# A change to a kernel

A Trainium2 kernel in raw Bass. Each change is traced through the code before it is run; then its result is given, and at the end why.

## The inputs

From the reference program:

~~~python
kernel_name = 'mk_macaron_d1_jaxref_r4_939477'
_drawn_inputs = setup_inputs
def setup_inputs(seed: int=0):
    np.random.seed(seed)
    _w = jnp.asarray
    def _L0_attn_setup():
        import jax, jax.numpy as jnp
        import numpy as np
        B, N, D, H = (2, 512, 256, 8)
        DH = D // H
        key = jax.random.key(seed)
        k0, k1, k2 = jax.random.split(key, 3)
        s = 1.0 / np.sqrt(D).astype(np.float32)
        return {'x': jax.random.normal(k0, (B, N, D), dtype=jnp.float32), 'w_qkv': jax.random.normal(k1, (3 * D, D), dtype=jnp.float32) * s, 'b_qkv': jnp.zeros((3 * D,), dtype=jnp.float32), 'w_o': jax.random.normal(k2, (D, D), dtype=jnp.float32) * s, 'b_o': jnp.zeros((D,), dtype=jnp.float32)}
    _L0_attn_in = _L0_attn_setup()
    def _L0_ffn_setup():
        import jax, jax.numpy as jnp
        import numpy as np
        from functools import partial
        HEADS = 16
        EPS = 1e-12
        def _l2_normalize(z):
            n = jnp.linalg.norm(z, axis=-1, keepdims=True)
            return z / jnp.maximum(n, EPS)
        key = jax.random.key(seed)
        kx, kq, kk, kv, ko, kf = jax.random.split(key, 6)
        B, S, D, L = (2, 512, 256, 256)
        scale = 0.02
        return {'x': jax.random.normal(kx, (B, S, D), dtype=jnp.float32), 'Wq': jax.random.normal(kq, (D, L), dtype=jnp.float32) * scale, 'Wk': jax.random.normal(kk, (D, L), dtype=jnp.float32) * scale, 'Wv': jax.random.normal(kv, (D, L), dtype=jnp.float32) * scale, 'Wo': jax.random.normal(ko, (L, D), dtype=jnp.float32) * scale, 'Wff': jax.random.normal(kf, (D, D), dtype=jnp.float32) * scale}
    _L0_ffn_in = _L0_ffn_setup()
    _d = {'L0_attn_x': _L0_attn_in['x'], 'L0_attn_w_qkv': _L0_attn_in['w_qkv'], 'L0_attn_b_qkv': _L0_attn_in['b_qkv'], 'L0_attn_w_o': _L0_attn_in['w_o'], 'L0_attn_b_o': _L0_attn_in['b_o'], 'L0_ffn_Wq': _L0_ffn_in['Wq'], 'L0_ffn_Wk': _L0_ffn_in['Wk'], 'L0_ffn_Wv': _L0_ffn_in['Wv'], 'L0_ffn_Wo': _L0_ffn_in['Wo'], 'L0_ffn_Wff': _L0_ffn_in['Wff']}
    _x0 = _d['L0_attn_x']
    _d['L0_attn_x'] = jax.random.normal(jax.random.fold_in(jax.random.key(seed), 1), (8, 1024, 256), dtype=_x0.dtype)
    del _x0
    return _d
def setup_inputs(seed=0):
    import zlib
    import numpy as np
    out = dict(_drawn_inputs(seed))
    spreads = {'L0_attn_b_qkv': (0.0, 0.1), 'L0_attn_b_o': (0.0, 0.8)}
    factors = {'L0_ffn_Wq': 8.0, 'L0_ffn_Wk': 8.0}
    for name, (base, spread) in spreads.items():
        noise = np.random.default_rng([zlib.crc32(name.encode()), seed]).standard_normal(out[name].shape)
        drawn = base * np.exp(spread * noise) if base else spread * noise
        out[name] = jnp.asarray(drawn.astype(out[name].dtype))
    for name, factor in factors.items():
        out[name] = (out[name] * factor).astype(out[name].dtype)
    return out
~~~

## The kernel

This version passes the check below. Parts that the changes do not touch are left out, as marked.

~~~python
import concourse.bass as bass
from concourse import mybir
from contextlib import ExitStack
def build_macaron(nc, x_in, w_qkv, b_qkv, w_o, b_o, Wq, Wk, Wv, Wo, Wff, out):
    f32, bf16 = mybir.dt.float32, mybir.dt.bfloat16
    ALU, ACT, AX = mybir.AluOpType, mybir.ActivationFunctionType, mybir.AxisListType
    B, N, D = x_in.shape
    P = 128
    DC = D // P
    NT = N // P
    BANK = 512
    NB = N // BANK
    FH, FD = 16, D // 16
    AH = 8
    QUARTERS = 4
    HQ = FH // QUARTERS
    TILES = FH * NT
    GROUPS = TILES // HQ
    QT = TILES // QUARTERS
    QG = GROUPS // QUARTERS
    HALVES = 2
    EG = 3
    NM = 8
    SLOTS = 3
    PHASES = 2 * B
    LINEAR = B + 1
    LN_EPS, NORM_EPS2 = 1e-5, 1e-24
    SCORE_SCALE = float(D) ** -0.5
    TERMS = [(0, 0), (0, 1), (1, 0), (1, 1), (0, 2), (2, 0), (1, 2), (2, 1)]
    STACK = 16 * len(TERMS) * HQ
    assert len(TERMS) * FD == P
    xs = nc.dram_tensor("x_slots", (3 * B, N, D), f32, kind="Internal").ap()
    def tokens(rows):
        return rows.rearrange("(t p) d -> p t d", p=P)
    def phase_steps(tiles, prep, post, linear):
        at = {}
        def put(tile, *step):
            at.setdefault(tile, []).append(step)
        if post:
            for t in range(NT):
                put(2 + 3 * t, "u", t)
            put(26, "u_floor")
            put(26, "u_norm")
            put(29, "w_floor")
            put(29, "w_norm")
            put(33, "gelu")
            for k in range(2):
                put(35 + 2 * k, "x1", k)
            if linear:
                for t in range(NT):
                    put(37 + t, "ln2_stats", t)
                put(46, "ln2_aggr")
                put(47, "ln2_rstd")
                for t in range(NT):
                    put(50 + t, "xn2", t)
                put(60, "gram", 0)
                put(64, "gram", 1)
                put(67, "xt2", 0)
                put(70, "T")
                put(73, "xt2", 1)
                put(77, "VK")
                put(84, "G")
                put(91, "H")
                for k in range(4):
                    put(94 + k, "xbias", k)
                for k in range(4):
                    put(100 + 3 * k, "y", k)
        if prep:
            for t in range(NT):
                put(6 + 2 * t, "ln_stats", t)
            put(22, "ln_aggr")
            put(23, "ln_rstd")
            for t in range(NT):
                put(26 + t, "xn", t)
            for dh in range(DC):
                put(36 + 3 * dh, "xt", dh)
            for i in range(4):
                put(42 + 3 * i, "qk", i)
            for k in range(4):
                put(54 + 3 * k, "v", k)
            for i in range(4, 8):
                put(112 + 3 * (i - 4), "qk", i)
        if not tiles:
            order = []
            for t in sorted(at):
                order += at[t]
            if prep:
                order.sort(key=lambda s: s[0] == "v")
            return order
        order = [("v_swap",)]
        for t in range(TILES):
            order += at.get(t, [])
            order.append(("tile", t))
            if t % HQ == 1 and t > HQ:
                order.append(("recip", t // HQ - 1))
            if t % HQ == 1 and t >= 2 * HQ:
                order.append(("av", t // HQ - 2, 0))
            if t % HQ == 3 and t >= 2 * HQ:
                order.append(("av", t // HQ - 2, 1))
            if t == TILES // 2 + 7:
                order.append(("z", 0))
        order.append(("recip", GROUPS - 1))
        for g in (GROUPS - 2, GROUPS - 1):
            for n in range(NB):
                order.append(("av", g, n))
        order.append(("z", 1))
        return order
    PSUM_STEPS = {"tile", "u", "gram", "xt2", "T", "VK", "G", "H", "y", "xt", "qk", "v"}
    PER = {"tile": TILES, "u": NT, "gram": DC, "xt2": DC, "T": 1, "VK": 1, "G": 1, "H": 1, "y": 4,
           "xt": DC, "qk": 8, "v": 4}
    prologue = phase_steps(False, True, False, False)
    linear_body = phase_steps(True, True, True, True)
    plain_body = phase_steps(True, True, True, False)
    epilogue = phase_steps(False, False, True, False)
    ctx = ExitStack()
    with ctx:
        def sb(name, shape, dt=f32):
            return ctx.enter_context(nc.sbuf_tensor(name, shape, dt))
        def sem(name):
            return ctx.enter_context(nc.semaphore(name))
# ... lines 121 to 134 left out
        E = sb("exp_ring", [P, EG * HQ, N])
        stack = [sb(f"kq_stack{i}", [P, 2, HQ, N], bf16) for i in range(2)]
        parts = [sb(f"kq_parts{h}", [P, 6, N], bf16) for h in range(HALVES)]
        qstage = sb("kq_stage", [P, 2, BANK])
        resid = sb("kq_rest", [P, BANK])
        vnext = sb("v_next", [P, NT, D])
        vcur = sb("v_now", [P, NT, D])
        vsc = [sb(f"v_scaled{a}", [P, EG, HQ, 2 * FD]) for a in range(2)]
        negmax = sb("neg_max", [P, NM])
        sums = sb("exp_sums", [P, EG, HQ])
        rsum = sb("exp_rsums", [P, EG, HQ])
        zT = sb("o_T", [P, HALVES, N])
        xp = sb("x_prep", [P, NT, D])
        xr = sb("x_post", [P, NT, D])
        XT = sb("xn_T", [P, DC, N])
# ... lines 150 to 162 left out
        S = sb("gram_then_vk", [P, DC, D + 1])
        VK = S
        T = sb("t_then_g", [P, DC, D])
        G = T
        H = sb("h", [P, DC, D])
        rrow = sb("r_row", [1, 2 * D])
        biasw = sb("bias_wide", [P, D])
        ring = ctx.enter_context(nc.psum_tensor("ring", [P, SLOTS, NB, BANK], f32))
        O = ctx.enter_context(nc.psum_tensor("o_acc", [P, NB, BANK], f32))
# ... lines 172 to 180 left out
        x_stored = sem("x_stored")
        out_stored = sem("out_stored")
        stacked = [sem(f"stacked{i}") for i in range(2)]
        const_ready = sem("const_ready")
        const_dve = sem("const_dve")
        setup_pe = sem("setup_pe")
        setup_act = sem("setup_act")
        filled = {k: sem(f"filled_{k}") for k in sorted(PSUM_STEPS)}
        max_ready = sem("max_ready")
        exp_done = sem("exp_done")
        rsum_ready = sem("rsum_ready")
        vsc_ready = sem("vsc_ready")
        av_done = sem("av_done")
        v_swapped = sem("v_swapped")
        z_act = sem("z_act")
        u_act = sem("u_act")
        w_sq = sem("w_sq")
# ... lines 198 to 205 left out
        ln_stats = sem("ln_stats")
        ln_aggr = sem("ln_aggr")
        rstd_ready = sem("rstd_ready")
        xn_ready = sem("xn_ready")
        xt_act = sem("xt_act")
        qk_act = sem("qk_act")
        split_step = sem("split_step")
        v_act = sem("v_act")
        ln2_stats = sem("ln2_stats")
        ln2_aggr = sem("ln2_aggr")
        rstd2_ready = sem("rstd2_ready")
        xn2_ready = sem("xn2_ready")
        xt2_act = sem("xt2_act")
        gram_act = sem("gram_act")
# ... lines 220 to 224 left out
        xbias_done = sem("xbias_done")
        y_dve = sem("y_dve")
        FREED = {"tile": [exp_done], "u": [w_sq], "gram": [gram_act], "xt2": [xt2_act],
                 "T": [T_act], "VK": [VK_dve], "G": [G_act], "H": [H_act, bias_dve],
                 "y": [y_dve], "xt": [xt_act], "qk": [qk_act], "v": [v_act]}
        START = 1
        COUNT_FROM_START = [*filled.values(), *dict.fromkeys(s for k in FREED for s in FREED[k]),
                            x_stored, out_stored, av_done, z_act, vsc_ready, xbias_done]
        PREP = {"xt", "qk", "v"}
        def index(step):
            return step[1] if len(step) > 1 else 0
        def before(p, kind):
            return (p + 1) * PER[kind] if kind in PREP else p * PER[kind]
        def slots_of(steps):
            found, n, had = {}, 0, {}
            for s in steps:
                if s[0] in PSUM_STEPS:
                    found[s] = (n % SLOTS, had.get(n % SLOTS))
                    had[n % SLOTS] = s
                    n += 1
            return found
        def sections(engine, part):
            part(prologue, -1, True)
            with engine.Fori(0, LINEAR) as p:
                part(linear_body, p, True)
            with engine.Fori(LINEAR, PHASES) as p:
                part(plain_body, p, False)
            part(epilogue, PHASES, False)
        block = ctx.enter_context(nc.Block())
        @block.sync
        def _(sp):
# ... lines 256 to 271 left out
            def stack_quarter(q, split=None):
                half, a = q // 2, q % 2
                for t, (kp, qp) in enumerate(TERMS):
                    for c in range(HQ):
                        rows = FD * (2 * c + a)
                        if split is not None and (t, c) == (len(TERMS) - 1, HQ - 1):
                            sp.wait_ge(split_step, split)
                        sp.dma_start(stack[q % 2][FD * t:FD * (t + 1), :, c, :],
                                     parts[half][rows:rows + FD, kp:qp + 4:3 + qp - kp, :]
                                     ).then_inc(stacked[q % 2], 16)
            sp.wait_ge(split_step, 16)
            stack_quarter(0)
            def phase(p, linear):
                if linear:
                    sp.wait_ge(x_stored, START + p * 16)
                    sp.wait_ge(x_copied, 32)
                    sp.dma_start(xr[:], tokens(xs[(p + PHASES - 1) % PHASES])).then_inc(xr_loaded, 16)
                else:
                    sp.wait_ge(x_stored, START + LINEAR * 16)
                    sp.wait_ge(out_stored, START + (p - LINEAR) * 16)
                    sp.dma_start(xr[:], tokens(xs[p - 1])).then_inc(xr_loaded, 16)
                sp.wait_ge(filled["y"], START + (p if linear else LINEAR) * 4)
                sp.wait_ge(filled["xt"], START + (p + 1) * DC)
                sp.dma_start(xp[:], tokens(xs[(p + 1) % PHASES])).then_inc(xp_loaded, 16)
                for q in (1, 2, 3):
                    sp.wait_ge(filled["tile"], START + p * TILES + QT * (q - 1))
                    stack_quarter(q, {1: (p + 1) * 32, 3: (p + 1) * 32 + 16}.get(q))
                sp.wait_ge(filled["tile"], START + p * TILES + QT * (QUARTERS - 1))
                stack_quarter(0)
                if linear:
                    sp.wait_ge(y_dve, START + (p + 1) * 4)
                    sp.dma_start(tokens(xs[(p + PHASES - 1) % PHASES + B]), xr[:]).then_inc(x_stored, 16)
                else:
                    sp.wait_ge(x1_done, (p + 1) * 2)
                    sp.dma_start(tokens(out[p - LINEAR]), xr[:]).then_inc(out_stored, 16)
# ... lines 307 to 319 left out
        def _(pool):
# ... lines 321 to 326 left out
            for a in range(2):
                nc.gpsimd.memset(vsc[a][:], 0.0).then_inc(const_ready, 1)
            pool.wait_ge(const_ready, 6)
            def part(steps, p, linear):
                for step in steps:
                    kind, i = step[0], index(step)
                    if kind == "ln_rstd":
                        pool.wait_ge(var_ready, p + 2)
                        nc.gpsimd.tensor_tensor(rstd[:], rstd[:], half_neg[:], ALU.pow).then_inc(rstd_ready, 1)
                    elif kind == "ln2_rstd":
                        pool.wait_ge(var2_ready, p + 1)
                        nc.gpsimd.tensor_tensor(rstd2[:], rstd2[:], half_neg[:], ALU.pow).then_inc(rstd2_ready, 1)
                    elif kind == "qk":
                        half, m, n = i // 4, (i // 2) % 2, i % 2
                        piece, rest = qstage[:, i % 2, :], resid[:]
                        zeros = zero[:, 0:1].to_broadcast([P, BANK])
                        def to(k):
                            return parts[half][:, 3 * m + k, n * BANK:(n + 1) * BANK]
                        at = (p + 1) * 32 + i * 4
                        pool.wait_ge(qk_act, START + (p + 1) * PER["qk"] + i + 1)
                        if i % 4 == 0 and not isinstance(p, int):
                            for s in stacked:
                                pool.wait_ge(s, p * 2 * STACK + (half + 1) * STACK)
                        nc.gpsimd.tensor_tensor(to(0), piece, zeros, ALU.add).then_inc(split_step, 1)
                        pool.wait_ge(split_step, at + 1)
                        nc.gpsimd.tensor_tensor(rest, piece, to(0), ALU.subtract).then_inc(split_step, 1)
# ... lines 353 to 357 left out
                    elif kind == "recip":
# ... lines 359 to 361 left out
                        pool.wait_ge(v_swapped, p + 1)
                        pool.wait_ge(rsum_ready, p * GROUPS + g + 1)
                        if g >= EG:
                            pool.wait_ge(av_done, START + p * GROUPS + g - EG + 1)
                        else:
                            pool.wait_ge(av_done, START + p * GROUPS)
# ... lines 368 to 395 left out
        def _(act):
# ... lines 397 to 405 left out
            def part(steps, p, linear):
                slot = slots_of(steps)
                for step in steps:
                    kind, i = step[0], index(step)
                    if kind in filled and kind != "y" and kind != "VK":
                        act.wait_ge(filled[kind], START + before(p, kind) + i + 1)
                        ps = ring[:, slot[step][0], :, :]
                    if kind == "tile":
                        g, c = i // HQ, i % HQ
                        act.wait_ge(max_ready, p * TILES + i + 1)
                        if c == 0:
                            if g >= EG:
                                act.wait_ge(av_done, START + p * GROUPS + g - EG + 1)
                            else:
                                act.wait_ge(av_done, START + p * GROUPS)
                        nc.scalar.activation(E[:, (g % EG) * HQ + c, :].rearrange("p (b n) -> p b n", b=NB),
                                             ps, ACT.Exp, bias=negmax[:, i % NM:i % NM + 1], scale=1.0,
                                             accum_out=sums[:, g % EG, c:c + 1]).then_inc(exp_done, 1)
                    elif kind == "z":
                        act.wait_ge(av_done, START + p * GROUPS + (i + 1) * GROUPS // 2)
                        act.wait_ge(filled["u"], START + (p + 1) * NT)
                        nc.scalar.copy(zT[:, i, :].rearrange("p (b n) -> p b n", b=NB), O[:]).then_inc(z_act, 1)
# ... lines 428 to 445 left out
                    elif kind == "qk":
                        if not isinstance(p, int) or i >= 2:
                            act.wait_ge(split_step, (p + 1) * 32 + 4 * (i - 1))
                        nc.scalar.activation(qstage[:, i % 2, :], ps[:, 0, :], ACT.Copy,
                                             scale=SCORE_SCALE if (i // 2) % 2 else 1.0).then_inc(qk_act, 1)
                    elif kind == "v":
                        act.wait_ge(v_swapped, p + 1)
                        nc.scalar.copy(vnext[:, 2 * i:2 * i + 2, :],
                                       ps[:, 0, :].rearrange("p (a n) -> p a n", a=2)).then_inc(v_act, 1)
                    elif kind == "gram":
                        act.wait_ge(filled["G"], START + p)
# ... lines 457 to 468 left out
        def _(dve):
            dve.wait_ge(const_ready, 6)
            nc.vector.tensor_reduce(mask[:], ident[:].rearrange("p (k j) -> p j k", j=AH),
                                    axis=AX.X, op=ALU.add).then_inc(const_dve, 1)
            nc.vector.memset(zT[:], 0.0).then_inc(const_dve, 1)
            nc.vector.memset(wb[:, :, D:D + 1], 1.0).then_inc(const_dve, 1)
            dve.wait_ge(w_loaded, 11 * 16)
            nc.vector.memset(nbrow[:, 0:D], 0.0).then_inc(const_dve, 1)
            for ec in range(DC):
# ... lines 478 to 483 left out
            def part(steps, p, linear):
                slot = slots_of(steps)
                for step in steps:
                    kind, i = step[0], index(step)
                    if kind in ("tile", "u", "VK", "H", "y"):
                        dve.wait_ge(filled[kind], START + before(p, kind) + i + 1)
                        ps = ring[:, slot[step][0], :, :]
                    if kind == "tile":
                        nc.vector.tensor_reduce(negmax[:, i % NM:i % NM + 1], ps, axis=AX.XY, op=ALU.max,
                                                negate=True).then_inc(max_ready, 1)
                    elif kind == "v_swap":
                        dve.wait_ge(v_act, START + (p + 1) * PER["v"])
                        dve.wait_ge(vsc_ready, START + p * GROUPS)
                        nc.vector.tensor_copy(vcur[:], vnext[:]).then_inc(v_swapped, 1)
                    elif kind == "recip":
                        dve.wait_ge(exp_done, START + p * TILES + HQ * (i + 1))
                        nc.vector.reciprocal(rsum[:, i % EG, :], sums[:, i % EG, :]).then_inc(rsum_ready, 1)
                    elif kind == "u":
                        dve.wait_ge(filled["xt2"], START + p * DC if linear else LINEAR * DC)
# ... lines 503 to 533 left out
                    elif kind == "ln2_rstd":
                        dve.wait_ge(ln2_aggr, (p + 1) * NT)
                        nc.vector.tensor_scalar(rstd2[:], mv2[:, :, 1], LN_EPS, None, ALU.add).then_inc(var2_ready, 1)
                    elif kind == "u_floor":
                        dve.wait_ge(u_act, (p + 1) * NT)
                        nc.vector.tensor_scalar(ssu[:], ssu[:], NORM_EPS2, None, ALU.max).then_inc(u_floored, 1)
                    elif kind == "w_floor":
                        dve.wait_ge(norm_step, p * 5 + 3)
                        nc.vector.tensor_scalar(ssw[:], ssw[:], NORM_EPS2, None, ALU.max).then_inc(w_floored, 1)
                    elif kind == "xn2":
# ... lines 544 to 563 left out
        def _(pe):
            mm = nc.tensor.matmul
            pe.wait_ge(const_ready, 6)
            pe.wait_ge(w_loaded, 11 * 16)
            for lc in range(DC):
                for mc in range(DC):
# ... lines 570 to 572 left out
            for ic in range(2 * DC):
                for dc in range(DC):
                    last = nc.tensor.transpose(ring[:, 1, dc, ic * P:(ic + 1) * P],
                                               kv_rows[:, ic, dc * P:(dc + 1) * P], ident[:])
            last.then_inc(setup_pe, 1)
            pe.wait_ge(const_dve, 8)
            for ec in range(DC):
# ... lines 580 to 588 left out
            last.then_inc(setup_pe, 1)
            pe.wait_ge(setup_act, 4)
            def part(steps, p, linear):
                slot = slots_of(steps)
                if not (isinstance(p, int) and p < 0):
                    pe.wait_ge(exp_done, START + p * TILES)
                    pe.wait_ge(v_act, START + (p + 1) * PER["v"])
                for step in steps:
                    kind, i = step[0], index(step)
                    if kind in PSUM_STEPS:
                        where, had = slot[step]
                        ps = ring[:, where, :, :]
                        if had is not None:
                            done = before(p, had[0]) + index(had) + 1
                            for s in FREED[had[0]]:
                                pe.wait_ge(s, START + done * (2 if s in (T_act, VK_dve) else 1))
                    if kind == "tile":
                        q, j, c = i // QT, (i % QT) // HQ, i % HQ
# ... lines 607 to 613 left out
                    elif kind == "av":
# ... lines 615 to 617 left out
                        if n == 0:
                            pe.wait_ge(vsc_ready, START + p * GROUPS + g + 1)
                            if a == 0 and j == 0:
                                pe.wait_ge(z_act, START + p * HALVES + half)
# ... lines 622 to 627 left out
                    elif kind == "u":
                        pe.wait_ge(z_act, START + p * HALVES)
# ... lines 630 to 646 left out
                    elif kind == "qk":
                        half, m, n = i // 4, (i // 2) % 2, i % 2
                        col = (D if m == 0 else 0) + half * P
                        pe.wait_ge(xt_act, START + (p + 2) * DC)
# ... lines 651 to 654 left out
                    elif kind == "v":
                        pe.wait_ge(xt_act, START + (p + 2) * DC)
# ... lines 657 to 718 left out
_INS = ['L0_attn_x', 'L0_attn_w_qkv', 'L0_attn_b_qkv', 'L0_attn_w_o', 'L0_attn_b_o', 'L0_ffn_Wq',
        'L0_ffn_Wk', 'L0_ffn_Wv', 'L0_ffn_Wo', 'L0_ffn_Wff']
_OUTS = [((8, 1024, 256), 'float32')]
def kernel(**inputs):
# ... lines 723 to 728 left out
    for name in _INS:
        a = _np.ascontiguousarray(inputs[name])
        arrays[f"in_{name}"] = a
        args.append(nc.dram_tensor(f"in_{name}", a.shape, _mybir.dt.from_np(a.dtype), kind="ExternalInput").ap())
    for i, (shape, dtype) in enumerate(_OUTS):
        dt = _mybir.dt.from_np(_np.dtype(dtype))
        args.append(nc.dram_tensor(f"out_{i}", shape, dt, kind="ExternalOutput").ap())
# ... lines 736 to 739 left out
~~~

## The check

Each version is built for the chip and then run in the instruction-level simulator with its race detector on. The run must end, and the outputs must be finite and agree with the reference within bounds. A version can fail by a data race, a semaphore race, a deadlock, NaN or inf, wrong values, a read of memory that it has not written, or a refusal by the build. The simulator fills memory that was never written with NaN and refuses most reads of bytes that still belong to an earlier tile. The race detector takes semaphore waits and drains, with what follows from them, as order. Queue order serves between TensorE's matmuls and transposes, except in the row-tile case below; on another engine it does not order a compute instruction's write after an earlier compute instruction's read, whatever the distance. It also counts as data races, when nothing orders them, two engines on one PSUM bank and 32-partition quadrant, reads included; two matmuls from different row tiles of one tiling mode into one bank and quadrant; and two Pool instructions in which different Q7 cores both read or both write the same 16 partitions, the cores being counted from each operand's start partition. A wait on an engine's compute instruction covers its earlier compute instructions. Most reads of SBUF or PSUM bytes last written under another tensor's name are refused, padding included.

## Change 1, to the kernel above

~~~diff
--- before.py
+++ after.py
@@ -19,8 +19,8 @@
     QT = TILES // QUARTERS
     QG = GROUPS // QUARTERS
     HALVES = 2
-    EG = 3
-    NM = 8
+    EG = 4
+    NM = EG * HQ
     SLOTS = 3
     PHASES = 2 * B
     LINEAR = B + 1
@@ -32,86 +32,73 @@
     xs = nc.dram_tensor("x_slots", (3 * B, N, D), f32, kind="Internal").ap()
     def tokens(rows):
         return rows.rearrange("(t p) d -> p t d", p=P)
-    def phase_steps(tiles, prep, post, linear):
-        at = {}
-        def put(tile, *step):
-            at.setdefault(tile, []).append(step)
+    def section_steps(tiles, prep, post, linear):
+        placed = []
+        def put(place, *step):
+            placed.append((place % TILES, len(placed), step))
+        for g in range(GROUPS):
+            if tiles or (post and g == GROUPS - 1):
+                put(HQ * g + 6.2, "recip", g)
+            for n in range(NB):
+                if tiles or (post and g >= GROUPS - 2):
+                    put(HQ * g + 9.8 + 2 * n, "av", g, n)
+        for half in range(HALVES):
+            if tiles or (post and half == 1):
+                put(HQ * GROUPS // 2 * (half + 1) + 8.3, "z", half)
+        if tiles:
+            for t in range(TILES):
+                put(t, "tile", t)
         if post:
-            for t in range(NT):
-                put(2 + 3 * t, "u", t)
-            put(26, "u_floor")
-            put(26, "u_norm")
-            put(29, "w_floor")
-            put(29, "w_norm")
-            put(33, "gelu")
+            for t, place in enumerate((13, 15, 20, 24, 29, 34, 37, 40)):
+                put(place - 0.5, "u", t)
+            put(43.5, "u_norm")
+            put(45.5, "w_norm")
+            put(48.5, "gelu")
             for k in range(2):
-                put(35 + 2 * k, "x1", k)
+                put(51.5 + 2 * k, "x1", k)
             if linear:
                 for t in range(NT):
-                    put(37 + t, "ln2_stats", t)
-                put(46, "ln2_aggr")
-                put(47, "ln2_rstd")
+                    put(55.6 + t, "ln2_stats", t)
+                put(63.6, "ln2_aggr")
+                put(64.6, "ln2_rstd")
                 for t in range(NT):
-                    put(50 + t, "xn2", t)
-                put(60, "gram", 0)
-                put(64, "gram", 1)
-                put(67, "xt2", 0)
-                put(70, "T")
-                put(73, "xt2", 1)
-                put(77, "VK")
-                put(84, "G")
-                put(91, "H")
+                    put(67.6 + t, "xn2", t)
+                for k in range(DC):
+                    put(77.6 + 4 * k, "gram", k)
+                    put(79.6 + 4 * k, "xt2", k)
+                put(87.6, "T")
+                put(92.6, "VK")
+                put(98.6, "G")
+                put(103.6, "H")
                 for k in range(4):
-                    put(94 + k, "xbias", k)
-                for k in range(4):
-                    put(100 + 3 * k, "y", k)
+                    put(104.7 + k, "xbias", k)
+                for k, place in enumerate((110, 113, 116, 120)):
+                    put(place + 0.6, "y", k)
         if prep:
             for t in range(NT):
-                put(6 + 2 * t, "ln_stats", t)
-            put(22, "ln_aggr")
-            put(23, "ln_rstd")
+                put(42.4 + 2 * t, "ln_stats", t)
+            put(58.4, "ln_aggr")
+            put(59.4, "ln_rstd")
             for t in range(NT):
-                put(26 + t, "xn", t)
-            for dh in range(DC):
-                put(36 + 3 * dh, "xt", dh)
-            for i in range(4):
-                put(42 + 3 * i, "qk", i)
-            for k in range(4):
-                put(54 + 3 * k, "v", k)
-            for i in range(4, 8):
-                put(112 + 3 * (i - 4), "qk", i)
-        if not tiles:
-            order = []
-            for t in sorted(at):
-                order += at[t]
-            if prep:
-                order.sort(key=lambda s: s[0] == "v")
-            return order
-        order = [("v_swap",)]
-        for t in range(TILES):
-            order += at.get(t, [])
-            order.append(("tile", t))
-            if t % HQ == 1 and t > HQ:
-                order.append(("recip", t // HQ - 1))
-            if t % HQ == 1 and t >= 2 * HQ:
-                order.append(("av", t // HQ - 2, 0))
-            if t % HQ == 3 and t >= 2 * HQ:
-                order.append(("av", t // HQ - 2, 1))
-            if t == TILES // 2 + 7:
-                order.append(("z", 0))
-        order.append(("recip", GROUPS - 1))
-        for g in (GROUPS - 2, GROUPS - 1):
-            for n in range(NB):
-                order.append(("av", g, n))
-        order.append(("z", 1))
-        return order
+                put(60.4 + t, "xn", t)
+            for k in range(DC):
+                put(70.7 + 3 * k, "xt", k)
+            for i, place in enumerate((83, 87, 91, 97)):
+                put(place - 0.4, "qk", i)
+            for k, place in enumerate((111, 119, 126)):
+                put(place - 0.3, "v", k)
+        if tiles:
+            put(5.7, "v", 3)
+            for i, place in enumerate((18, 23, 27, 33)):
+                put(place - 0.4, "qk", 4 + i)
+        return [step for _, _, step in sorted(placed)]
     PSUM_STEPS = {"tile", "u", "gram", "xt2", "T", "VK", "G", "H", "y", "xt", "qk", "v"}
     PER = {"tile": TILES, "u": NT, "gram": DC, "xt2": DC, "T": 1, "VK": 1, "G": 1, "H": 1, "y": 4,
            "xt": DC, "qk": 8, "v": 4}
-    prologue = phase_steps(False, True, False, False)
-    linear_body = phase_steps(True, True, True, True)
-    plain_body = phase_steps(True, True, True, False)
-    epilogue = phase_steps(False, False, True, False)
+    prologue = section_steps(False, True, False, False)
+    linear_body = section_steps(True, True, True, True)
+    plain_body = section_steps(True, True, True, False)
+    epilogue = section_steps(False, False, True, False)
     ctx = ExitStack()
     with ctx:
         def sb(name, shape, dt=f32):
@@ -134,10 +121,9 @@
         zero = sb("zero", [P, 1])
         E = sb("exp_ring", [P, EG * HQ, N])
         stack = [sb(f"kq_stack{i}", [P, 2, HQ, N], bf16) for i in range(2)]
-        parts = [sb(f"kq_parts{h}", [P, 6, N], bf16) for h in range(HALVES)]
+        parts = sb("kq_parts", [P, 6, N], bf16)
         qstage = sb("kq_stage", [P, 2, BANK])
         resid = sb("kq_rest", [P, BANK])
-        vnext = sb("v_next", [P, NT, D])
         vcur = sb("v_now", [P, NT, D])
         vsc = [sb(f"v_scaled{a}", [P, EG, HQ, 2 * FD]) for a in range(2)]
         negmax = sb("neg_max", [P, NM])
@@ -191,8 +177,7 @@
         rsum_ready = sem("rsum_ready")
         vsc_ready = sem("vsc_ready")
         av_done = sem("av_done")
-        v_swapped = sem("v_swapped")
-        z_act = sem("z_act")
+        z_dve = sem("z_dve")
         u_act = sem("u_act")
         w_sq = sem("w_sq")
         w_dve = sem("w_dve")
@@ -224,19 +209,39 @@
         bias_dve = sem("bias_dve")
         xbias_done = sem("xbias_done")
         y_dve = sem("y_dve")
-        FREED = {"tile": [exp_done], "u": [w_sq], "gram": [gram_act], "xt2": [xt2_act],
+        FREED = {"tile": [max_ready], "u": [w_sq], "gram": [gram_act], "xt2": [xt2_act],
                  "T": [T_act], "VK": [VK_dve], "G": [G_act], "H": [H_act, bias_dve],
                  "y": [y_dve], "xt": [xt_act], "qk": [qk_act], "v": [v_act]}
-        START = 1
+        START = 2
         COUNT_FROM_START = [*filled.values(), *dict.fromkeys(s for k in FREED for s in FREED[k]),
-                            x_stored, out_stored, av_done, z_act, vsc_ready, xbias_done]
-        PREP = {"xt", "qk", "v"}
+                            exp_done, x_stored, out_stored, av_done, z_dve, vsc_ready, xbias_done]
+        AHEAD = {"xt": DC, "qk": 4, "v": 3}
+        def before(p, kind):
+            return p * PER[kind] + AHEAD.get(kind, 0) if not (isinstance(p, int) and p < 0) else 0
+        def ranks(steps):
+            found, n = {}, {}
+            for s in steps:
+                if len(s) < 3 or s[2] == 0:
+                    n[s[0]] = n.get(s[0], -1) + 1
+                found[s] = n[s[0]]
+            return found
         def index(step):
             return step[1] if len(step) > 1 else 0
-        def before(p, kind):
-            return (p + 1) * PER[kind] if kind in PREP else p * PER[kind]
+        def av_count(p, g):
+            return START + p * GROUPS + g + 3
+        LAST_SLOTS = [("last",) + s for s in linear_body if s[0] in PSUM_STEPS][-SLOTS:]
+        assert LAST_SLOTS == [("last",) + s for s in plain_body if s[0] in PSUM_STEPS][-SLOTS:]
+        assert LAST_SLOTS[0][1] == prologue[-1][0] == "v"
+        for steps in (prologue, linear_body, plain_body):
+            assert len([s for s in steps if s[0] in PSUM_STEPS]) % SLOTS == 0
+        def slot_done(p, rank, step):
+            if step[0] == "last":
+                kind = step[1]
+                return before(p, kind) - PER[kind] + 1 + ranks(linear_body)[step[1:]]
+            return before(p, step[0]) + rank[step] + 1
         def slots_of(steps):
-            found, n, had = {}, 0, {}
+            found, n = {}, 0
+            had = {} if steps is prologue else dict(enumerate(LAST_SLOTS))
             for s in steps:
                 if s[0] in PSUM_STEPS:
                     found[s] = (n % SLOTS, had.get(n % SLOTS))
@@ -269,19 +274,18 @@
             sp.dma_start(bob[:], b_o.rearrange("(a n) -> a n", a=1).to_broadcast([P, D])).then_inc(w_loaded, 16)
             sp.dma_start(xs[PHASES - 1], x_in[0]).then_inc(x_copied, 16)
             sp.dma_start(xs[0:B], x_in).then_inc(x_copied, 16)
-            def stack_quarter(q, split=None):
-                half, a = q // 2, q % 2
+            def stack_quarter(q):
                 for t, (kp, qp) in enumerate(TERMS):
                     for c in range(HQ):
-                        rows = FD * (2 * c + a)
-                        if split is not None and (t, c) == (len(TERMS) - 1, HQ - 1):
-                            sp.wait_ge(split_step, split)
+                        rows = FD * (2 * c + q % 2)
                         sp.dma_start(stack[q % 2][FD * t:FD * (t + 1), :, c, :],
-                                     parts[half][rows:rows + FD, kp:qp + 4:3 + qp - kp, :]
+                                     parts[rows:rows + FD, kp:qp + 4:3 + qp - kp, :]
                                      ).then_inc(stacked[q % 2], 16)
             sp.wait_ge(split_step, 16)
             stack_quarter(0)
             def phase(p, linear):
+                sp.wait_ge(filled["tile"], START + p * TILES)
+                stack_quarter(1)
                 if linear:
                     sp.wait_ge(x_stored, START + p * 16)
                     sp.wait_ge(x_copied, 32)
@@ -293,10 +297,11 @@
                 sp.wait_ge(filled["y"], START + (p if linear else LINEAR) * 4)
                 sp.wait_ge(filled["xt"], START + (p + 1) * DC)
                 sp.dma_start(xp[:], tokens(xs[(p + 1) % PHASES])).then_inc(xp_loaded, 16)
-                for q in (1, 2, 3):
-                    sp.wait_ge(filled["tile"], START + p * TILES + QT * (q - 1))
-                    stack_quarter(q, {1: (p + 1) * 32, 3: (p + 1) * 32 + 16}.get(q))
-                sp.wait_ge(filled["tile"], START + p * TILES + QT * (QUARTERS - 1))
+                sp.wait_ge(split_step, (p + 1) * 32)
+                stack_quarter(2)
+                sp.wait_ge(filled["tile"], START + p * TILES + 2 * QT)
+                stack_quarter(3)
+                sp.wait_ge(split_step, (p + 1) * 32 + 16)
                 stack_quarter(0)
                 if linear:
                     sp.wait_ge(y_dve, START + (p + 1) * 4)
@@ -326,10 +331,12 @@
             nc.gpsimd.memset(zero[:], 0.0).then_inc(const_ready, 1)
             for a in range(2):
                 nc.gpsimd.memset(vsc[a][:], 0.0).then_inc(const_ready, 1)
-            pool.wait_ge(const_ready, 6)
+            nc.gpsimd.memset(vcur[:, NT - 1, :], 0.0).then_inc(const_ready, 1)
+            pool.wait_ge(const_ready, 7)
             def part(steps, p, linear):
+                rank = ranks(steps)
                 for step in steps:
-                    kind, i = step[0], index(step)
+                    kind, i, r = step[0], index(step), rank[step]
                     if kind == "ln_rstd":
                         pool.wait_ge(var_ready, p + 2)
                         nc.gpsimd.tensor_tensor(rstd[:], rstd[:], half_neg[:], ALU.pow).then_inc(rstd_ready, 1)
@@ -338,15 +345,15 @@
                         nc.gpsimd.tensor_tensor(rstd2[:], rstd2[:], half_neg[:], ALU.pow).then_inc(rstd2_ready, 1)
                     elif kind == "qk":
                         half, m, n = i // 4, (i // 2) % 2, i % 2
-                        piece, rest = qstage[:, i % 2, :], resid[:]
+                        piece, rest = qstage[:, r % 2, :], resid[:]
                         zeros = zero[:, 0:1].to_broadcast([P, BANK])
                         def to(k):
-                            return parts[half][:, 3 * m + k, n * BANK:(n + 1) * BANK]
-                        at = (p + 1) * 32 + i * 4
-                        pool.wait_ge(qk_act, START + (p + 1) * PER["qk"] + i + 1)
-                        if i % 4 == 0 and not isinstance(p, int):
+                            return parts[:, 3 * m + k, n * BANK:(n + 1) * BANK]
+                        at = (before(p, "qk") + r) * 4
+                        pool.wait_ge(qk_act, START + before(p, "qk") + r + 1)
+                        if i % 4 == 0 and steps is not prologue:
                             for s in stacked:
-                                pool.wait_ge(s, p * 2 * STACK + (half + 1) * STACK)
+                                pool.wait_ge(s, (p * 2 + (1 if half else 2)) * STACK)
                         nc.gpsimd.tensor_tensor(to(0), piece, zeros, ALU.add).then_inc(split_step, 1)
                         pool.wait_ge(split_step, at + 1)
                         nc.gpsimd.tensor_tensor(rest, piece, to(0), ALU.subtract).then_inc(split_step, 1)
@@ -359,12 +366,9 @@
                         g = i
                         q, j = g // QG, g % QG
                         half, a = q // 2, q % 2
-                        pool.wait_ge(v_swapped, p + 1)
-                        pool.wait_ge(rsum_ready, p * GROUPS + g + 1)
-                        if g >= EG:
-                            pool.wait_ge(av_done, START + p * GROUPS + g - EG + 1)
-                        else:
-                            pool.wait_ge(av_done, START + p * GROUPS)
+                        pool.wait_ge(rsum_ready, p * GROUPS + r + 1)
+                        if g in (0, 6):
+                            pool.wait_ge(v_act, START + before(p, "v") + (1 if g == 6 else 0))
                         heads = vcur[:, j, half * P:(half + 1) * P].rearrange(
                             "p (c a d) -> p c a d", c=HQ, a=2)[:, :, a, :]
                         nc.gpsimd.tensor_tensor(
@@ -404,27 +408,18 @@
             nc.scalar.copy(wow[:, :, D:2 * D],
                            ring[:, 0, 0, :].rearrange("p (a n) -> p a n", a=2)).then_inc(setup_act, 1)
             def part(steps, p, linear):
-                slot = slots_of(steps)
+                slot, rank = slots_of(steps), ranks(steps)
                 for step in steps:
-                    kind, i = step[0], index(step)
-                    if kind in filled and kind != "y" and kind != "VK":
-                        act.wait_ge(filled[kind], START + before(p, kind) + i + 1)
+                    kind, i, r = step[0], index(step), rank[step]
+                    if kind in filled and kind not in ("tile", "y", "VK"):
+                        act.wait_ge(filled[kind], START + before(p, kind) + r + 1)
                         ps = ring[:, slot[step][0], :, :]
                     if kind == "tile":
                         g, c = i // HQ, i % HQ
-                        act.wait_ge(max_ready, p * TILES + i + 1)
-                        if c == 0:
-                            if g >= EG:
-                                act.wait_ge(av_done, START + p * GROUPS + g - EG + 1)
-                            else:
-                                act.wait_ge(av_done, START + p * GROUPS)
-                        nc.scalar.activation(E[:, (g % EG) * HQ + c, :].rearrange("p (b n) -> p b n", b=NB),
-                                             ps, ACT.Exp, bias=negmax[:, i % NM:i % NM + 1], scale=1.0,
+                        act.wait_ge(max_ready, START + p * TILES + i + 1)
+                        e = E[:, (g % EG) * HQ + c, :]
+                        nc.scalar.activation(e, e, ACT.Exp, bias=negmax[:, i % NM:i % NM + 1], scale=-1.0,
                                              accum_out=sums[:, g % EG, c:c + 1]).then_inc(exp_done, 1)
-                    elif kind == "z":
-                        act.wait_ge(av_done, START + p * GROUPS + (i + 1) * GROUPS // 2)
-                        act.wait_ge(filled["u"], START + (p + 1) * NT)
-                        nc.scalar.copy(zT[:, i, :].rearrange("p (b n) -> p b n", b=NB), O[:]).then_inc(z_act, 1)
                     elif kind == "u":
                         nc.scalar.activation(ps[:, 0, 0:D], ps[:, 0, 0:D], ACT.Square,
                                              accum_out=ssu[:, i:i + 1]).then_inc(u_act, 1)
@@ -444,13 +439,16 @@
                         act.wait_ge(filled["xt"], START + (p + 2) * DC)
                         nc.scalar.copy(XT2[:, i, :].rearrange("p (b n) -> p b n", b=NB), ps).then_inc(xt2_act, 1)
                     elif kind == "qk":
-                        if not isinstance(p, int) or i >= 2:
-                            act.wait_ge(split_step, (p + 1) * 32 + 4 * (i - 1))
-                        nc.scalar.activation(qstage[:, i % 2, :], ps[:, 0, :], ACT.Copy,
+                        if steps is not prologue or r >= 2:
+                            act.wait_ge(split_step, (before(p, "qk") + r - 1) * 4)
+                        nc.scalar.activation(qstage[:, r % 2, :], ps[:, 0, :], ACT.Copy,
                                              scale=SCORE_SCALE if (i // 2) % 2 else 1.0).then_inc(qk_act, 1)
                     elif kind == "v":
-                        act.wait_ge(v_swapped, p + 1)
-                        nc.scalar.copy(vnext[:, 2 * i:2 * i + 2, :],
+                        if i == 3:
+                            act.wait_ge(vsc_ready, START + p * GROUPS + 1)
+                        elif steps is not prologue:
+                            act.wait_ge(vsc_ready, START + p * GROUPS + 3 * QG + 2 * i + 1 + 2)
+                        nc.scalar.copy(vcur[:, 2 * i:2 * i + 2, :],
                                        ps[:, 0, :].rearrange("p (a n) -> p a n", a=2)).then_inc(v_act, 1)
                     elif kind == "gram":
                         act.wait_ge(filled["G"], START + p)
@@ -467,10 +465,12 @@
             sections(act, part)
         @block.vector
         def _(dve):
-            dve.wait_ge(const_ready, 6)
+            dve.wait_ge(const_ready, 7)
             nc.vector.tensor_reduce(mask[:], ident[:].rearrange("p (k j) -> p j k", j=AH),
                                     axis=AX.X, op=ALU.add).then_inc(const_dve, 1)
             nc.vector.memset(zT[:], 0.0).then_inc(const_dve, 1)
+            nc.vector.memset(E[:, 2 * HQ:4 * HQ, :], 0.0).then_inc(const_dve, 1)
+            nc.vector.memset(sums[:, EG - 1, :], 1.0).then_inc(const_dve, 1)
             nc.vector.memset(wb[:, :, D:D + 1], 1.0).then_inc(const_dve, 1)
             dve.wait_ge(w_loaded, 11 * 16)
             nc.vector.memset(nbrow[:, 0:D], 0.0).then_inc(const_dve, 1)
@@ -482,21 +482,30 @@
                                     ALU.mult).then_inc(const_dve, 1)
             nc.vector.tensor_copy(bqb[:], bqc[:].unsqueeze(2).to_broadcast([P, DC, P])).then_inc(const_dve, 1)
             def part(steps, p, linear):
-                slot = slots_of(steps)
+                slot, rank = slots_of(steps), ranks(steps)
                 for step in steps:
-                    kind, i = step[0], index(step)
+                    kind, i, r = step[0], index(step), rank[step]
                     if kind in ("tile", "u", "VK", "H", "y"):
-                        dve.wait_ge(filled[kind], START + before(p, kind) + i + 1)
+                        dve.wait_ge(filled[kind], START + before(p, kind) + r + 1)
                         ps = ring[:, slot[step][0], :, :]
                     if kind == "tile":
-                        nc.vector.tensor_reduce(negmax[:, i % NM:i % NM + 1], ps, axis=AX.XY, op=ALU.max,
-                                                negate=True).then_inc(max_ready, 1)
-                    elif kind == "v_swap":
-                        dve.wait_ge(v_act, START + (p + 1) * PER["v"])
-                        dve.wait_ge(vsc_ready, START + p * GROUPS)
-                        nc.vector.tensor_copy(vcur[:], vnext[:]).then_inc(v_swapped, 1)
+                        g, c = i // HQ, i % HQ
+                        if c == 0:
+                            had = av_count(p, g - EG)
+                            dve.wait_ge(av_done, had)
+                        nc.vector.tensor_scalar(
+                            E[:, (g % EG) * HQ + c, :].rearrange("p (b n) -> p b n", b=NB), ps, -1.0, None,
+                            ALU.mult, ALU.min, accum_out=negmax[:, i % NM:i % NM + 1]).then_inc(max_ready, 1)
+                    elif kind == "z":
+                        if i == 1:
+                            dve.wait_ge(av_done, av_count(p - 1, GROUPS - 1))
+                            dve.wait_ge(filled["u"], START + p * NT)
+                        else:
+                            dve.wait_ge(av_done, av_count(p, GROUPS // 2 - 1))
+                            dve.wait_ge(filled["u"], START + (p + 1) * NT)
+                        nc.vector.tensor_copy(zT[:, i, :].rearrange("p (b n) -> p b n", b=NB), O[:]).then_inc(z_dve, 1)
                     elif kind == "recip":
-                        dve.wait_ge(exp_done, START + p * TILES + HQ * (i + 1))
+                        dve.wait_ge(exp_done, START + p * TILES + HQ * r)
                         nc.vector.reciprocal(rsum[:, i % EG, :], sums[:, i % EG, :]).then_inc(rsum_ready, 1)
                     elif kind == "u":
                         dve.wait_ge(filled["xt2"], START + p * DC if linear else LINEAR * DC)
@@ -534,10 +543,10 @@
                     elif kind == "ln2_rstd":
                         dve.wait_ge(ln2_aggr, (p + 1) * NT)
                         nc.vector.tensor_scalar(rstd2[:], mv2[:, :, 1], LN_EPS, None, ALU.add).then_inc(var2_ready, 1)
-                    elif kind == "u_floor":
+                    elif kind == "u_norm":
                         dve.wait_ge(u_act, (p + 1) * NT)
                         nc.vector.tensor_scalar(ssu[:], ssu[:], NORM_EPS2, None, ALU.max).then_inc(u_floored, 1)
-                    elif kind == "w_floor":
+                    elif kind == "w_norm":
                         dve.wait_ge(norm_step, p * 5 + 3)
                         nc.vector.tensor_scalar(ssw[:], ssw[:], NORM_EPS2, None, ALU.max).then_inc(w_floored, 1)
                     elif kind == "xn2":
@@ -563,7 +572,7 @@
         @block.tensor
         def _(pe):
             mm = nc.tensor.matmul
-            pe.wait_ge(const_ready, 6)
+            pe.wait_ge(const_ready, 7)
             pe.wait_ge(w_loaded, 11 * 16)
             for lc in range(DC):
                 for mc in range(DC):
@@ -575,7 +584,7 @@
                     last = nc.tensor.transpose(ring[:, 1, dc, ic * P:(ic + 1) * P],
                                                kv_rows[:, ic, dc * P:(dc + 1) * P], ident[:])
             last.then_inc(setup_pe, 1)
-            pe.wait_ge(const_dve, 8)
+            pe.wait_ge(const_dve, 10)
             for ec in range(DC):
                 for jc in range(DC):
                     last = nc.tensor.transpose(ring[:, 2, 0, jc * D + ec * P:jc * D + (ec + 1) * P],
@@ -588,19 +597,20 @@
                               wff_sb[:, mc, :], start=(mc == 0), stop=(mc == DC - 1))
             last.then_inc(setup_pe, 1)
             pe.wait_ge(setup_act, 4)
+            for c in range(HQ):
+                for n in range(NB):
+                    mm(O[32 * c:32 * c + 32, n, :], vsc[1][:, 2, c, :], E[:, 2 * HQ + c, n * BANK:(n + 1) * BANK],
+                       start=True, stop=False)
             def part(steps, p, linear):
-                slot = slots_of(steps)
-                if not (isinstance(p, int) and p < 0):
-                    pe.wait_ge(exp_done, START + p * TILES)
-                    pe.wait_ge(v_act, START + (p + 1) * PER["v"])
+                slot, rank = slots_of(steps), ranks(steps)
                 for step in steps:
-                    kind, i = step[0], index(step)
+                    kind, i, r = step[0], index(step), rank[step]
                     if kind in PSUM_STEPS:
                         where, had = slot[step]
                         ps = ring[:, where, :, :]
                         if had is not None:
-                            done = before(p, had[0]) + index(had) + 1
-                            for s in FREED[had[0]]:
+                            done = slot_done(p, rank, had)
+                            for s in FREED[had[1] if had[0] == "last" else had[0]]:
                                 pe.wait_ge(s, START + done * (2 if s in (T_act, VK_dve) else 1))
                     if kind == "tile":
                         q, j, c = i // QT, (i % QT) // HQ, i % HQ
@@ -616,9 +626,9 @@
                         q, j = g // QG, g % QG
                         half, a = q // 2, q % 2
                         if n == 0:
-                            pe.wait_ge(vsc_ready, START + p * GROUPS + g + 1)
+                            pe.wait_ge(vsc_ready, START + p * GROUPS + r + 1)
                             if a == 0 and j == 0:
-                                pe.wait_ge(z_act, START + p * HALVES + half)
+                                pe.wait_ge(z_dve, START + p * HALVES + half + 1)
                         for c in range(HQ):
                             last = mm(O[32 * c:32 * c + 32, n, :], vsc[a][:, g % EG, c, :],
                                       E[:, (g % EG) * HQ + c, n * BANK:(n + 1) * BANK],
@@ -626,7 +636,7 @@
                         if n == NB - 1:
                             last.then_inc(av_done, 1)
                     elif kind == "u":
-                        pe.wait_ge(z_act, START + p * HALVES)
+                        pe.wait_ge(z_dve, START + p * HALVES + 1)
                         for n in range(2):
                             for h in range(HALVES):
                                 last = mm(ps[:, n, 0:D], zT[:, h, i * P:(i + 1) * P],
@@ -647,13 +657,13 @@
                     elif kind == "qk":
                         half, m, n = i // 4, (i // 2) % 2, i % 2
                         col = (D if m == 0 else 0) + half * P
-                        pe.wait_ge(xt_act, START + (p + 2) * DC)
+                        pe.wait_ge(xt_act, START + (p + (1 if half else 2)) * DC)
                         for dc in range(DC):
                             last = mm(ps[:, 0, :], wqkv[:, dc, col:col + P],
                                       XT[:, dc, n * BANK:(n + 1) * BANK], start=(dc == 0), stop=(dc == DC - 1))
                         last.then_inc(filled["qk"], 1)
                     elif kind == "v":
-                        pe.wait_ge(xt_act, START + (p + 2) * DC)
+                        pe.wait_ge(xt_act, START + (p + (1 if i == 3 else 2)) * DC)
                         for k in range(2):
                             t = 2 * i + k
                             for dc in range(DC):
~~~

### Trace

1. Hunks in order.
 - `EG` 3→4, `NM` = 16: E, vsc, sums, rsum and negmax rings.
 - `section_steps`: places taken modulo TILES, so trailing `recip`, `av`, `z` move into the next section; `v` 3 and `qk` 4..7 are placed there directly.
 - One `parts`, no `vnext`.
 - `v_swapped` and `z_act` go, `z_dve` comes; `START` is 2; `FREED["tile"]` becomes `max_ready`.
 - `before`, `ranks`, `av_count`, `LAST_SLOTS`, `slot_done`: counts and ring slots.
 - SP: stacking waits for stack[0], stack[1].
 - Pool: memset of vcur's last row; qk waits; recip waits reduced.
 - ACT: Exp in place on E; z moves off ACT; v writes vcur directly.
 - DVE: memsets of E slots 2..3 and sums slot 3; tile copy with `accum_out`; z copy; floor steps renamed.
 - PE: zero matmuls into O; section-entry waits dropped; new counts for av, u, qk, v.

2. Constants. NT=8, TILES=128, HQ=4, GROUPS=32, QT=32, QG=8, PHASES=16, LINEAR=9. SBUF per partition: E +16384 bytes, vsc +1024, sums, rsum and negmax +64; parts −12288, vnext −8192. The sum falls by 3008 bytes.

3. Order produced. `recip` g sits at 4g+6.2: g=30 at 126.2, g=31 at 130.2→2.2. `av` g sits at 4g+9.8 and 4g+11.8: g=29 at 125.8 and 127.8, g=30 at 1.8 and 3.8, g=31 at 5.8 and 7.8. In a body, recip 31 therefore has rank 0 and recip g rank g+1. av 30 has rank 0, av 31 rank 1, av g rank g+2. `z` 1 sits at 8.3, `z` 0 at 72.3.

4. Ring slots. The linear body has 162 PSUM steps, the plain body 150, the prologue 9: all multiples of 3. The last three are v 2 (125.7), tile 126, tile 127, so the asserts hold. For p=0, slot 0 waits for v_act at before(0)=3, 3−4+1+3 = 3 past START, which is the whole prologue's v. The waits for slots 1 and 2 are START−1 and START, met at once, but the slot 0 wait on the same queue already covers v 1 and v 2. The slots are protected.

5. Does freeing a tile at `max_ready` lose an order on E or negmax? Tile 4g on DVE has `dve.wait_ge(av_done, had)` with `av_count(p, g-EG)`. av g completes as number 32p+g+3, which matches `av_count`. For p=0, g=0 the value is 1, below START; g=2 asks for av 30, g=3 for av 31. That av completion follows vsc_ready, rsum_ready and exp_done of group g−4, so E slot g%4, negmax (16 entries, exactly four groups) and vsc slot g%4 are all past their readers. sums: recip g−4 precedes tile 4g on DVE and ACT waits for that tile's max_ready. The chain covers the Pool waits that were removed.

6. New tile arithmetic. E receives −s, the accumulator takes the min of −s, which is −max; `scale=-1.0` with that bias gives exp(s−max). PSUM input fp32, SBUF output: legal for VectorE. The accumulator's starting rule for `ALU.min` is not stated by the Trainium skill; the verdict does not lean on it.

7. vcur. `v` 0 in a body waits START+32p+27. Recip 25 (j=1, last quarter) is number 27 in its section, so it closes. `v` 3 waits START+32p+1, which is recip 31, the last reader of row 7. Recip 6 waits for v_act 4p+3+1, which is v 3. Recip 31 of section 0 reads row 7, written by the new memset before const_ready 7.

8. parts and stack. STACK=512. qk 4..7 (17.6 to 32.6) wait (2p+1)·512 on both, meaning quarters 0 and 1 are copied out. qk 0..3 wait (2p+2)·512. `stack_quarter(2)` waits split_step 32(p+1); that follows qk 7, issued on PE after tile 31. A wait on PE's qk covers the earlier tiles, so stack[0] is read out. Quarter 0 waits for 16 more, after qk 3 at 96.6, behind tile 95. Both overwrites are ordered.

9. z and O. The setup matmuls write zeros with `start=True` into both banks, after const_dve 10 (8 plus two memsets). In section p, z 1 is z_dve number 2p+1 and z 0 is 2p+2; av 0 waits 2p+1, av 16 waits 2p+2, u waits 2p+1. These agree.

10. av against vsc_ready. Does the rank count match the recips?
 `pe.wait_ge(vsc_ready, START + p * GROUPS + r + 1)`.
 Recip g is vsc_ready number 32p+g+2; av g has r=g+2 and asks for 32p+g+3, that is recip g+1. The wait is one recip too late.
 - Body, first trip: av 30 asks 32p+1 = recip 31; av 31 asks 32p+2 = recip 0 of this phase. Recip 0 needs tiles 0..3 exponentiated and v_act at 4p+3; PE issues those tiles before 5.8, and v 2 came earlier. It is met.
 - Middle: av 10 asks recip 11, needing tiles 44..47, issued before place 49.8. Met.
 - Last: av 29, r=31, asks 32p+32 = recip 30, needing tiles up to 123, issued before 125.8. Met.
 So the bodies run, merely delayed.

11. The same wait in the epilogue, p=16. `if tiles or (post and g == GROUPS - 1)` puts in only recip 31. `post and g >= GROUPS - 2` puts in av 30 (rank 0) and av 31 (rank 1). Sixteen bodies of 32 recips leave vsc_ready at START+512; the epilogue's single recip raises it to START+513. av 30 asks START+513: met. av 31 asks START+512+1+1 = START+514. Is there another increment? The prologue places no recip, since `tiles` and `post` are both false there. The Pool increment line is left out, but the printed v waits of step 7 and the former `START + p * GROUPS + g + 1` both count one per group. No further recip exists, so PE stops at av 31, n=0.

12. Consequence. DVE's z 1 waits `av_count(15, 31)` = START+514 av completions, of which PE supplies 513; the epilogue's `u` follows av 31 on PE's queue. u, the norms, gelu and x1 never happen, and the last output block is never produced. Nothing on another engine can release PE.

13. Ranking. The epilogue wait for a 33rd-plus-one recip is certain on every schedule. The late wait only adds order, so it creates no race in the bodies, and steps 4 to 9 found no unordered access there. The forecast is a hang after all sixteen phases' bodies, at the epilogue's av 31.

Verdict before the run: it deadlocks (chance of passing: 4 in 100).

### Result

The version deadlocked.

~~~text
DeadlockException: Deadlock detected!
simulate(): machine quiescent with 25 timeline(s) still parked — deadlock:
  Core 0: DVE waits for PE, PE waits for PL, PL waits for DVE.
  The program has branches, so an instruction said to be still to come may never run.
  Core 0: DVE is stuck at I-2898 (TensorScalarPtr, kernel.py:496): filled_tile (Sem118) is 4 and must be >= 5. PE I-4726 (Matmult, kernel.py:621) adds 1 on each pass of its loop, and PE is stuck in that loop at I-4739; 255 more instructio
~~~

## Trying a fix

Step 10 found the late wait. filled_tile 4 is START plus tiles 0 and 1; tile 2 needs 5. PE sits at av 30 (place 1.8), likely I-4739, asking vsc_ready START+1. Pool's recip 31 needs DVE's (2.2), behind tile 2. Each av must ask one less.

~~~diff
--- before.py
+++ after.py
@@ -627,5 +627,5 @@
                         half, a = q // 2, q % 2
                         if n == 0:
-                            pe.wait_ge(vsc_ready, START + p * GROUPS + r + 1)
+                            pe.wait_ge(vsc_ready, START + p * GROUPS + r)
                             if a == 0 and j == 0:
                                 pe.wait_ge(z_dve, START + p * HALVES + half + 1)
~~~

Recip g is number 32p+g+2 and av g has rank g+2, so each av now waits for exactly its own recip. In the first section av 30 passes at START and reads cleared operands; in the epilogue av 31 asks START+513, which exists. The chain from av completion back to E, sums and vsc stays whole. The remaining risk is a count in a left-out line, or a race that the early hang hid. Chance of passing: 84 in 100.

The patched version passed the check.

The run confirms the repair: the hang is gone and the check passes (not run on a chip). The patch cures the fault, adds no order and gives up no part of the change. One word of the forecast is too wide: "each av now waits for exactly its own recip" fails for av 30 of the first phase, which has no recip; it passes at START and reads zeros. The cause marked I-4739 as likely. No other printed place shows the same slip.

## Why change 1 failed

The rule comes from the code and the message: each queue meets its waits in order, and a wait must not need work that stands, on another queue, behind a step that needs something the waiting engine issues only after that wait. Before the change, recips went in order of g within a phase, so recip g was number g+1 and `g + 1` was exact. The rank in the new order already holds that one. A chip would hang too (not run): the Trainium skill lists an unsatisfiable set of semaphore waits as a cause of hangs.

The trace in hindsight. Step 10 found the faulty line and the off-by-one count; the hang was then placed in the wrong section. False there: "So the bodies run, merely delayed", and "It is met" and the two "Met" for av 31, 10 and 29. Tiles 6, 50 and 126 lie between those av steps (5.8, 49.8, 125.8) and the recips they await (6.2, 50.2, 126.2), so DVE cannot reach the recip. Step 13's "a hang after all sixteen phases' bodies" is false: it is the first body. Its "is certain on every schedule" is false too, since no schedule reaches the epilogue. The epilogue shortfall of step 11, 513 against 514, agrees with the printed code but no run reaches it; the patched version asks 513 there. Step 11 leaned on a left-out Pool increment.

To carry over. When a wait count or the order of the steps is changed in a software-pipelined schedule, follow the awaited step's whole producer chain, queue by queue: no step of it may stand behind a step that needs something the waiting engine issues only after the wait. That the tiles the awaited step reads are already issued is not enough.
